# A change to a kernel

A Trainium2 kernel in raw Bass. Each change is traced through the code before it is run; then its result is given, and at the end why.

## The inputs

From the reference program:

~~~python
kernel_name = 'mk_seq_preln_d2_jaxref_r8_2ea513'
~~~

The reference program's inputs, by name, type and shape:

~~~text
L0_attn_x: float32 [2, 1024, 128]
L0_attn_Wg: float32 [128, 128]
L0_attn_bg: float32 [128]
L0_attn_Wv: float32 [128, 128]
L0_attn_bv: float32 [128]
L0_attn_Wd: float32 [128, 128]
L0_attn_bd: float32 [128]
L0_ffn_norm_scale: float32 [128]
L0_ffn_w_router: float32 [8, 128]
L0_ffn_w_up: float32 [8, 512, 128]
L0_ffn_w_down: float32 [8, 128, 256]
L1_attn_Wqkv: float32 [1536, 128]
L1_attn_Wo: float32 [128, 512]
L1_ffn_Wr: float32 [128, 8]
L1_ffn_br: float32 [8]
L1_ffn_W1: float32 [8, 128, 512]
L1_ffn_b1: float32 [8, 512]
L1_ffn_W2: float32 [8, 512, 128]
L1_ffn_b2: float32 [8, 128]
~~~

## The kernel

This version passes the check below. Parts that the changes do not touch are left out, as marked.

~~~python
import math
from contextlib import ExitStack
import concourse.bass as bass
from concourse import mybir
F32 = mybir.dt.float32
F32R = mybir.dt.float32r
BF16 = mybir.dt.bfloat16
F16 = mybir.dt.float16
U32 = mybir.dt.uint32
ALU = mybir.AluOpType
ACT = mybir.ActivationFunctionType
AX_X = mybir.AxisListType.X
P = 128
D = 128
B, T = 2, 1024
NT = B * T // P
TB = T // P
G = 512
NG = B * T // G
GB = T // G
TG = G // P
EPS_LN, EPS_RMS = 1e-5, 1e-6
NE, HID = 8, 256
HC = HID // P
NH, HD = 8, 64
NP = B * NH // 2
NHD = B * NH
FF = 512
FC = FF // P
PT_RING = 7
P32_RING = 4
VONE = HD
VREST = HD + 1
VCOLS = 2 * HD + 2
P_SCALE = 16.0
V_SCALE = 1024.0
SCORE_BANKS = (2, 3, 7)
LAG = 4
STEPS = [(g, j, max(G * g, P * j), G * (g + 1) - max(G * g, P * j)) for g in range(GB) for j in range(TG * (g + 1))]
NS = len(STEPS)
HALF = (slice(0, HD), slice(HD, 2 * HD))
SHIFT_ROW = (HD, 0)
WITH_SHIFT = (slice(0, HD + 1), slice(0, 2 * HD))
POOL_STEPS = (0, 2, 4, 6, 8)
CHUNK_ORDER = [(4, 1), (2, 0), (3, 0), (4, 0), (5, 0), (6, 1), (6, 0), (7, 0), (7, 1), (1, 0), (5, 1), (0, 0)]
CHUNKS = [(i, c, min(G, P * (i + 1) - G * c)) for i, c in CHUNK_ORDER]
NC = len(CHUNKS)
TURN_AT = 7
MAX_AT = [(1, NC - TURN_AT + k) if k < TURN_AT else (2, k - TURN_AT) for k in range(NS)]
PROJ_AT = {0: 0, 1: 1, 3: 2, 4: 3}
ROUND_AT = {4: (0, 0), 5: (0, 1), 6: (1, 0), 7: (1, 1)}
BESIDE = {
# ... lines 53 to 66 left out
def mixed_layers_kernel(nc, x, wg, wv0, wd, gate_bias, ns, wr0, wexp, wqk, wv, wo, wr1, br1, wffn, b2,
                        ident_d, mask_d, maskt_d, pe_d, iota_d, out):
    with ExitStack() as ctx:
        def sb(name, shape, dt=F32):
            return ctx.enter_context(nc.sbuf_tensor(name, shape, dt))
        def pb(name):
            return ctx.enter_context(nc.psum_tensor(name, [P, G], F32))
        def sem(name):
            return ctx.enter_context(nc.semaphore(name))
        xres = sb("xres", [P, NT, D])
        xn = sb("xn", [P, NT, D])
        xT = sb("xT", [P, B * T])
        stats = sb("stats", [P, NT, 6])
        mv = sb("mv", [P, NT, 2])
# ... lines 81 to 90 left out
        iota = sb("iota", [P, NE])
        ones = sb("ones", [P, P])
        rec_bias = sb("rec_bias", [P, 3])
        ns_sb = sb("ns_sb", [P, 1])
# ... lines 95 to 121 left out
        before = p32[:].rearrange("p a n -> p (a n)")
        w_rec = before[:, 0:3 * D].rearrange("p (w n) -> p w n", w=3)
        mask, maskt = before[:, 3 * D:3 * D + P], before[:, 3 * D + P:3 * D + 2 * P]
        wv2 = before[:, 2 * G:3 * G]
# ... lines 126 to 149 left out
        bank = [pb(f"bank{i}") for i in range(8)]
        ld_x, ld_rec, ld_w = [sem("ld_x0"), sem("ld_x1")], sem("ld_rec"), sem("ld_w")
        ld_up, ld_down = [sem("ld_up0"), sem("ld_up1")], [sem("ld_down0"), sem("ld_down1")]
        ld_ffn, ld_ffn2 = [sem("ld_ffn0"), sem("ld_ffn1")], [sem("ld_ffn20"), sem("ld_ffn21")]
        consts, narrowed = sem("consts"), sem("narrowed")
        bn = [sem(f"bn{s}") for s in range(4)]
        mvr = [sem(f"mv{s}") for s in range(4)]
# ... lines 157 to 160 left out
        xtr = [sem(f"xt{s}") for s in range(4)]
        proj0, gates = sem("proj0"), sem("gates")
        dvs, krow = sem("dvs"), sem("krow")
        scanned, back, res1 = sem("scanned"), sem("back"), sem("res1")
        wsplit, xrest = sem("wsplit"), sem("xrest")
        rms, routed, skipped = sem("rms"), sem("routed"), sem("skipped")
# ... lines 167 to 178 left out
        out_v = out.rearrange("(t p) d -> p t d", p=P)
        loads_rec = [(ident[:], ident_d), (w_rec[:, 0, :], wg), (w_rec[:, 1, :], wv0), (w_rec[:, 2, :], wd),
                     (rec_bias[:], gate_bias)]
        loads = [(ns_sb[:], ns), (wr0_sb[:], wr0), (iota[:], iota_d), (mask[:], mask_d), (maskt[:], maskt_d),
                 (pe[:], pe_d), (wqk_sb[:], wqk), (wv_sb[:], wv), (wo_sb[:], wo), (wr1_sb[:], wr1), (br1_sb[:], br1)]
        ALL_REC, ALL_W = 16 * len(loads_rec), 16 * len(loads)
# ... lines 185 to 196 left out
            def copies(pr):
                for a in range(2):
                    sp.wait_ge(hi, 4 * pr + 2 * a + 2)
                    own, other = HALF[a], HALF[1 - a]
                    sp.dma_start(qm[own, pr % 2, a, :].bitcast(F32), qs[own, pr % 2, a, :].bitcast(F32)).then_inc(dup, 16)
                    sp.dma_start(kd[other, pr % 2, a, :].bitcast(F32), kd[own, pr % 2, a, :].bitcast(F32)).then_inc(dup, 16)
            def chosen_expert(b):
                sp.wait_ge(idx, 2 * (b + 1))
                e = sp.value_load(top1i[0:1, b, 0:1], min_val=0, max_val=NE - 1)
                first, second = slice(0, FF + FC), slice(FF + FC, FF + FC + FC * D)
                sp.dma_start(wffn_sb[b][:, first], wffn[bass.ds(e, 1), :, first].rearrange("a p n -> (a p) n")).then_inc(ld_ffn[b], 16)
                sp.dma_start(wffn_sb[b][:, second], wffn[bass.ds(e, 1), :, second].rearrange("a p n -> (a p) n")).then_inc(ld_ffn2[b], 16)
                sp.dma_start(b2_sb[:, b, :], b2[bass.ds(e, 1), :]).then_inc(ld_ffn2[b], 16)
            def store(g):
                sp.wait_ge(res4, g + 1)
                sp.dma_start(out_v[:, TG * g:TG * (g + 1), :], xres[:, TG * g:TG * (g + 1), :]).then_inc(stored, 16)
# ... lines 213 to 227 left out
        def probability_rest(engine, eng, n, k, done):
            u, w = NS * n + k, STEPS[k][3]
            eng.wait_ge(ex, u + 1)
            if u >= PT_RING:
                eng.wait_ge(pv, u - PT_RING + 1)
            engine.tensor_tensor(pl[:, u % PT_RING, 0:w], p32[:, u % P32_RING, 0:w], ph[:, u % PT_RING, 0:w],
                                 ALU.subtract).then_inc(done, 1)
        def rests(n, k):
            by_pool = n * len(POOL_STEPS) + sum(s <= k for s in POOL_STEPS)
            return by_pool, NS * n + k + 1 - by_pool
        @block.gpsimd
        def _(pool):
            nc.gpsimd.memset(mhalf[:], -0.5).then_inc(consts, 1)
            nc.gpsimd.memset(ones[:], 1.0).then_inc(consts, 1)
            nc.gpsimd.memset(vals[:, :, :, VONE:VONE + 1], 1.0).then_inc(consts, 1)
            nc.gpsimd.memset(mx[:], -3.0e38).then_inc(consts, 1)
            nc.gpsimd.memset(euler[:], math.e).then_inc(consts, 1)
            pool.wait_ge(consts, 5)
            def inverse_deviation(s, b):
                t = slice(TB * b, TB * (b + 1))
                pool.wait_ge(mvr[s], TB * (b + 1))
                nc.gpsimd.tensor_scalar_add(rtmp[:, 0, t], mv[:, t, 1], EPS_LN).then_inc(ve, 1)
                veq[0] += 1
                pool.wait_ge(ve, veq[0])
                nc.gpsimd.tensor_tensor(rstd[:, t], rtmp[:, 0, t], mhalf[:, t], ALU.pow).then_inc(rs[s], 1)
                pool.wait_ge(rs[s], b + 1)
            veq = [0]
            def inverse_rms(b):
                t = slice(TB * b, TB * (b + 1))
                pool.wait_ge(mvr[1], TB * (b + 1))
                nc.gpsimd.tensor_scalar(rtmp[:, 1, t], mv[:, t, 1], 1.0 + EPS_RMS, EPS_RMS * EPS_LN, ALU.mult,
                                        ALU.add).then_inc(ve, 1)
                veq[0] += 1
                pool.wait_ge(ve, veq[0])
                nc.gpsimd.tensor_tensor(rrms[:, t], rtmp[:, 1, t], mhalf[:, t], ALU.pow).then_inc(rrmsr, 1)
                pool.wait_ge(rrmsr, b + 1)
            def second_weight(b):
                t = slice(TB * b, TB * (b + 1))
                pool.wait_ge(gapr, b + 1)
                nc.gpsimd.tensor_tensor(egap[:, t], euler[:, t], gap[:, t], ALU.pow).then_inc(egr, 1)
                pool.wait_ge(egr, b + 1)
            def value_norms():
                pool.wait_ge(ld_w, ALL_W)
                nc.gpsimd.tensor_tensor(wv2[:], wv_sb[:], wv_sb[:], ALU.mult).then_inc(wsq, 1)
            def value_scales():
                pool.wait_ge(vnp, 1)
                nc.gpsimd.tensor_tensor(vnorm[:, 1, :], vnorm[:, 0, :], mhalf[:, 0:FC], ALU.pow).then_inc(vnr, 1)
                pool.wait_ge(vnr, 1)
            def split_weights(w):
                pool.wait_ge(ld_up[w % 2], 16 * (w // 2 + 1))
                if w >= 2:
                    pool.wait_ge(up, GB * HC * (w - 1))
                whole = wexp_sb[:, w % 2, 0:2 * HID]
                nc.gpsimd.tensor_copy(wsp[:, w % 2, 0, :], whole).then_inc(wsplit, 1)
                pool.wait_ge(wsplit, 2 * w + 1)
                nc.gpsimd.tensor_tensor(wsp[:, w % 2, 1, :], whole, wsp[:, w % 2, 0, :].bitcast(F32),
                                        ALU.subtract).then_inc(wsplit, 1)
            def shift_rows():
                for i, (dst, value) in enumerate(((qm[0:HD, :, 1, :], 0.0), (kl[0:HD, :, 1, :], 0.0), (kl[0:1, :, 1, :], 1.0),
                                                  (kl[HD:HD + 1, :, 0, :], 1.0))):
                    nc.gpsimd.memset(dst.bitcast(F32), value).then_inc(krow, 1)
                    pool.wait_ge(krow, i + 1)
            inverse_deviation(0, 0)
            inverse_deviation(0, 1)
            split_weights(0)
            split_weights(1)
            shift_rows()
            value_norms()
            inverse_rms(0)
            inverse_deviation(1, 0)
            second_weight(0)
            split_weights(2)
            inverse_rms(1)
            inverse_deviation(1, 1)
            for w in range(3, 6):
                split_weights(w)
            second_weight(1)
            split_weights(6)
            value_scales()
            for w in range(7, NE + 3):
                split_weights(w)
            inverse_deviation(2, 0)
            for w in range(NE + 3, 2 * NE):
                split_weights(w)
            def key_rest(pr, a):
                pool.wait_ge(hi, 4 * pr + 2 * a + 2)
                own = HALF[a]
                nc.gpsimd.tensor_tensor(kl[own, pr % 2, a, :], qk[own, 1, :], kd[own, pr % 2, a, :].bitcast(F32),
                                        ALU.subtract).then_inc(klo, 1)
                pool.wait_ge(klo, 2 * pr + a + 1)
            key_rest(0, 0)
            key_rest(0, 1)
            inverse_deviation(2, 1)
            for n in range(NHD):
                for i, k in enumerate(POOL_STEPS):
                    probability_rest(nc.gpsimd, pool, n, k, plp)
                    pool.wait_ge(plp, rests(n, k)[0])
                    if n % 2 and i == 2 and (n + 1) // 2 < NP:
                        key_rest((n + 1) // 2, 1)
                if n % 2 == 0 and n // 2 + 1 < NP:
                    key_rest(n // 2 + 1, 0)
                if n == 11:
                    inverse_deviation(3, 0)
            inverse_deviation(3, 1)
        @block.scalar
        def _(act):
            for dst, src in loads_rec:
                act.dma_start(dst, src).then_inc(ld_rec, 16)
            for dst, src in loads:
                act.dma_start(dst, src).then_inc(ld_w, 16)
            def turn(s, g, src, scale=1.0):
                act.wait_ge(tr[s], g + 1)
                nc.scalar.activation(xT[:, G * g:G * (g + 1)], src[:], ACT.Copy, scale=scale).then_inc(xtr[s], 1)
            def scaled_turn(g):
                act.wait_ge(tr[1], g + 1)
                nc.scalar.activation(xhi[:, G * g:G * (g + 1)], bank[g % 2][:], ACT.Copy, scale=ns_sb[:, 0:1])
                turn(1, g, bank[g % 2], ns_sb[:, 0:1])
            def recurrent_gates(g):
                act.wait_ge(proj0, g + 1)
                if g >= 2:
                    act.wait_ge(scanned, g - 1)
                for w, (dst, func) in enumerate(((sig, ACT.Sigmoid), (tnh, ACT.Tanh), (dec, ACT.Sigmoid))):
                    nc.scalar.activation(dst[:, g % 2, :], bank[2 + w][:], func,
                                         bias=rec_bias[:, w:w + 1]).then_inc(gates, 1)
            def expert(w):
                for u in range(w * GB * HC, (w + 1) * GB * HC):
                    act.wait_ge(up, u + 1)
                    if u >= 2:
                        act.wait_ge(hd, u - 1)
                    nc.scalar.activation(silu[:, u % 2, :], bank[2 + 2 * (u % 2)][:], ACT.Silu).then_inc(si, 1)
            def values(t, src):
                act.wait_ge(vp, t + 1)
                nc.scalar.copy(vals[:, t, :, 0:HD], src[:].rearrange("p (h d) -> p h d", h=NH)).then_inc(vhr, 1)
            def out_turn(t, src):
                act.wait_ge(ot, t + 1)
                if t >= 2:
                    act.wait_ge(yo, t - 1)
                nc.scalar.copy(attT[:, t % 2].rearrange("p c n -> p (c n)"), src[:]).then_inc(otr, 1)
            def ffn_turn(g, src):
                act.wait_ge(tr[3], g + 1)
                nc.scalar.activation(xT[:, G * g:G * (g + 1)], src[:], ACT.Copy,
                                     accum_out=tok_sum[:, g:g + 1]).then_inc(xtr[3], 1)
            def ffn_up(u, src):
                g, c = u // FC, u % FC
                b = g // GB
                act.wait_ge(ld_ffn[b], 16)
                act.wait_ge(h2, u + 1)
                if g >= 2:
                    act.wait_ge(y2, g - 1)
                nc.scalar.activation(hid2[:, g % 2, c, :], src[:], ACT.Relu,
                                     bias=wffn_sb[b][:, FF + c:FF + c + 1]).then_inc(h2r, 1)
            act.wait_ge(ld_rec, ALL_REC)
            turn(0, 0, bank[0])
            turn(0, 1, bank[1])
            recurrent_gates(0)
            recurrent_gates(1)
            turn(0, 2, bank[0])
            turn(0, 3, bank[1])
            recurrent_gates(2)
            recurrent_gates(3)
            act.wait_ge(ld_w, ALL_W)
            scaled_turn(0)
            scaled_turn(1)
            for w in range(3):
                expert(w)
            scaled_turn(2)
            scaled_turn(3)
            nc.scalar.copy(identb[:], ident[:]).then_inc(narrowed, 1)
            nc.scalar.copy(maskb[:], mask[:]).then_inc(narrowed, 1)
            nc.scalar.copy(masktb[:], maskt[:]).then_inc(narrowed, 1)
            for w in range(3, NE + 3):
                expert(w)
            turn(2, 0, bank[0])
            turn(2, 1, bank[1])
            for w in range(NE + 3, 2 * NE):
                expert(w)
            def round_half(pr, a, r):
                act.wait_ge(qkd, 4 * pr + 2 * r + 2)
                if pr:
                    act.wait_ge(st, NS * 2 * (pr - 1) + 1)
                dst = (qs, kd)[r]
                nc.scalar.copy(dst[HALF[a], pr % 2, a, :], qk[HALF[a], r, :]).then_inc(hi, 1)
            for a in range(2):
                for r in range(2):
                    round_half(0, a, r)
            for t in range(TB):
                values(t, bank[2 + t % 4])
            for n in range(NHD):
                for k, (g, j, q0, w) in enumerate(STEPS):
                    u = NS * n + k
                    act.wait_ge(st, u + 1)
                    if u >= PT_RING:
                        act.wait_ge(pv, u - PT_RING + 1)
                    if u >= P32_RING:
                        by_pool, by_vector = rests(*divmod(u - P32_RING, NS))
                        if (u - P32_RING) % NS in POOL_STEPS:
                            act.wait_ge(plp, by_pool)
                        else:
                            act.wait_ge(pld, by_vector)
                    nc.scalar.activation(ph[:, u % PT_RING, 0:w], bank[SCORE_BANKS[u % 3]][:, 0:w], ACT.Exp,
                                         scale=HD ** -0.5)
                    nc.scalar.activation(p32[:, u % P32_RING, 0:w], bank[SCORE_BANKS[u % 3]][:, 0:w], ACT.Exp,
                                         scale=HD ** -0.5).then_inc(ex, 1)
                    if n % 2 == 0 and n // 2 + 1 < NP and k in ROUND_AT:
                        round_half(n // 2 + 1, *ROUND_AT[k])
                    work, i = BESIDE.get(n, {}).get(k, ("", 0))
                    if work == "turn":
                        turn(2, i, bank[6])
                    elif work == "values":
                        values(i, bank[6])
                    elif work == "out_turn":
                        out_turn(i, bank[6])
                    elif work == "ffn_turn":
# ... lines 441 to 450 left out
        def _(dve):
            links = [0]
            def link(ins):
                links[0] += 1
                ins.then_inc(dvs, 1)
                dve.wait_ge(dvs, links[0])
            def tile_stats(s, tiles):
                for t in tiles:
                    nc.vector.bn_stats(stats[:, t, :], xres[:, t, :]).then_inc(bn[s], 1)
            def tile_moments(s, tiles):
                dve.wait_ge(bn[s], tiles.stop)
                for t in tiles:
                    nc.vector.bn_aggr(mv[:, t, :], stats[:, t, :]).then_inc(mvr[s], 1)
            def norm_stats(s, b):
                tile_stats(s, range(TB * b, TB * (b + 1)))
                tile_moments(s, range(TB * b, TB * (b + 1)))
            def norm_apply(s, b):
                dve.wait_ge(rs[s], b + 1)
                dve.wait_ge(mvr[s], TB * (b + 1))
                for t in range(TB * b, TB * (b + 1)):
                    nc.vector.tensor_scalar(xn[:, t, :], xres[:, t, :], mv[:, t, 0:1], rstd[:, t:t + 1],
                                            ALU.subtract, ALU.mult).then_inc(xnr[s], 1)
            def residual(g, src, ready, value, done):
                dve.wait_ge(ready, value)
                tg = slice(TG * g, TG * (g + 1))
                nc.vector.tensor_tensor(xres[:, tg, :], xres[:, tg, :], src[:].rearrange("p (t d) -> p t d", t=TG),
                                        ALU.add).then_inc(done, 1)
            def scan(g):
                dve.wait_ge(gates, 3 * (g + 1))
                if g >= 2:
                    dve.wait_ge(scanned, g - 1)
                nc.vector.tensor_tensor(scan_in[:, g % 2, :], sig[:, g % 2, :], tnh[:, g % 2, :], ALU.mult).then_inc(dvs, 1)
                nc.vector.tensor_scalar(dec[:, g % 2, :], dec[:, g % 2, :], 0.998, 0.001, ALU.mult, ALU.add).then_inc(dvs, 1)
                links[0] += 2
                dve.wait_ge(dvs, links[0])
                if g % GB:
                    dve.wait_ge(scanned, g)
                first = 0.0 if g % GB == 0 else hT[:, G * g - 1:G * g]
                nc.vector.tensor_tensor_scan(hT[:, G * g:G * (g + 1)], dec[:, g % 2, :], scan_in[:, g % 2, :], first,
                                             ALU.mult, ALU.add).then_inc(scanned, 1)
            def rms_apply(b):
                dve.wait_ge(rrmsr, b + 1)
                for t in range(TB * b, TB * (b + 1)):
                    nc.vector.tensor_scalar(xrms[:, t, :], xres[:, t, :], mv[:, t, 0:1], rrms[:, t:t + 1],
                                            ALU.subtract, ALU.mult).then_inc(rms, 1)
            def skip(b):
                norm_apply(1, b)
                dve.wait_ge(xnr[1], TB * (b + 1))
                dve.wait_ge(rms, TB * (b + 1))
                tb = slice(TB * b, TB * (b + 1))
                nc.vector.tensor_tensor(xres[:, tb, :], xres[:, tb, :], xn[:, tb, :], ALU.add).then_inc(skipped, 1)
            def token_rest(g):
                dve.wait_ge(xtr[1], g + 1)
                tok = slice(G * g, G * (g + 1))
                nc.vector.tensor_tensor(xlo[:, tok], xT[:, tok], xhi[:, tok].bitcast(F32), ALU.subtract).then_inc(xrest, 1)
            def route(b):
                tb = slice(TB * b, TB * (b + 1))
                dve.wait_ge(rout, b + 1)
                nc.vector.tensor_copy(scores[:, tb, :], bank[0][:, 0:TB * NE].rearrange("p (t e) -> p t e", t=TB)).then_inc(routed, 1)
                dve.wait_ge(routed, b + 1)
                for t in range(TB * b, TB * (b + 1)):
                    ins = nc.vector.max(top[:, t, :], scores[:, t, :])
                link(ins)
                nc.vector.tensor_tensor(gap[:, tb], top[:, tb, 1], top[:, tb, 0], ALU.subtract).then_inc(gapr, 1)
                for t in range(TB * b, TB * (b + 1)):
                    ins = nc.vector.max_index(topi[:, t, :], top[:, t, :], scores[:, t, :])
                link(ins)
                link(nc.vector.tensor_copy(topf[:, tb, :], topi[:, tb, 0:2]))
                for r in range(2):
                    ins = nc.vector.tensor_tensor(chosen[:, r, tb], iota[:].unsqueeze(1).to_broadcast([P, TB, NE]),
                                                  topf[:, tb, r:r + 1].to_broadcast([P, TB, NE]), ALU.is_equal)
                dve.wait_ge(egr, b + 1)
                link(nc.vector.tensor_scalar(prob[:, 1, tb], egap[:, tb], 1.0, None, ALU.add))
                link(nc.vector.reciprocal(prob[:, 0, tb], prob[:, 1, tb]))
                link(nc.vector.tensor_tensor(prob[:, 1, tb], prob[:, 0, tb], egap[:, tb], ALU.mult))
                for r in range(2):
                    ins = nc.vector.tensor_tensor(chosen[:, r, tb], chosen[:, r, tb],
                                                  prob[:, r, tb].unsqueeze(2).to_broadcast([P, TB, NE]), ALU.mult)
                link(ins)
                nc.vector.tensor_tensor(cw[:, tb], chosen[:, 0, tb], chosen[:, 1, tb], ALU.add).then_inc(cwr, 1)
            def combine(v):
                w, g = v // GB, v // (NE * GB) * GB + v % GB
                dve.wait_ge(dn, v + 1)
                if w % NE == 0:
                    dve.wait_ge(cwr, w // NE + 1)
                    dve.wait_ge(skipped, w // NE + 1)
                else:
                    dve.wait_ge(cmb, v - GB + 1)
                for i in range(TG):
                    t = TG * g + i
                    ins = nc.vector.scalar_tensor_tensor(xres[:, t, :], bank[6 + v % 2][:, D * i:D * (i + 1)],
                                                         cw[:, t, w % NE:w % NE + 1], xres[:, t, :], ALU.mult, ALU.add)
                ins.then_inc(cmb, 1)
            def expert(w):
                for v in range(w * GB, (w + 1) * GB):
                    for u in range(v * HC, (v + 1) * HC):
                        dve.wait_ge(si, u + 1)
                        if u >= 4:
                            dve.wait_ge(dn, u // HC - 1)
                        nc.vector.tensor_tensor(hid[:, u % 4, :], bank[3 + 2 * (u % 2)][:], silu[:, u % 2, :],
                                                ALU.mult).then_inc(hd, 1)
                    if v:
                        combine(v - 1)
            for b in range(B):
                dve.wait_ge(ld_x[b], 16 * GB)
                norm_stats(0, b)
                if b:
                    norm_apply(0, b - 1)
            norm_apply(0, B - 1)
            scan(0)
            scan(1)
            for g in range(GB):
                residual(g, bank[g % 2], back, g + 1, res1)
            dve.wait_ge(res1, GB)
            norm_stats(1, 0)
            scan(2)
            scan(3)
            rms_apply(0)
            for g in range(GB, NG):
                residual(g, bank[6 + g % 2], back, g + 1, res1)
            token_rest(0)
            token_rest(1)
            skip(0)
            route(0)
            expert(0)
            dve.wait_ge(res1, NG)
            norm_stats(1, 1)
            expert(1)
            rms_apply(1)
            expert(2)
            skip(1)
            expert(3)
            token_rest(2)
            token_rest(3)
            expert(4)
            route(1)
            for w in range(5, NE + 1):
                expert(w)
                if w == 5:
                    dve.wait_ge(consts, 5)
                    dve.wait_ge(ld_w, ALL_W)
                    dve.wait_ge(vn, 1)
                    nc.vector.tensor_scalar(vnorm[:, 0, :], bank[1][:, 0:FC], D / V_SCALE ** 2, 1e-30, ALU.mult,
                                            ALU.add).then_inc(vnp, 1)
                elif w == 6:
                    dve.wait_ge(vnr, 1)
                    for c in range(FC):
                        ins = nc.vector.tensor_scalar(wv2[:, P * c:P * (c + 1)], ident[:], vnorm[:, 1, c:c + 1], None, ALU.mult)
                    ins.then_inc(vdg, 1)
                    link(nc.vector.reciprocal(vnorm[:, 2, :], vnorm[:, 1, :]))
                    for c in range(FC):
                        ins = nc.vector.tensor_scalar(wo_sb[:, c, :], wo_sb[:, c, :], vnorm[:, 2, c:c + 1], None, ALU.mult)
                    ins.then_inc(wor, 1)
                elif w == 7:
                    dve.wait_ge(vbc, 1)
                    nc.vector.tensor_tensor(wv_sb[:], wv_sb[:], bank[1][:], ALU.mult).then_inc(wvr, 1)
            dve.wait_ge(cmb, NE * GB)
            norm_stats(2, 0)
            expert(NE + 1)
            norm_apply(2, 0)
            for w in range(NE + 2, 2 * NE):
                expert(w)
            combine(2 * NE * GB - 1)
            def evacuate(pr, r):
                dve.wait_ge(pj, 4 * pr + r + 1)
                if pr:
                    dve.wait_ge(hi, 4 * pr)
                    dve.wait_ge(qlo, 2 * pr)
                    dve.wait_ge(klo, 2 * pr)
                half = slice(G * (r % 2), G * (r % 2 + 1))
                nc.vector.tensor_tensor(qk[:, r // 2, half], bank[6 if pr else 2 + r][:], pe[:, half], ALU.add).then_inc(qkd, 1)
            def query_rest(pr, a):
                dve.wait_ge(hi, 4 * pr + 2 * a + 1)
                own, other = HALF[a], HALF[1 - a]
                nc.vector.tensor_tensor(qs[other, pr % 2, a, :], qk[own, 0, :], qs[own, pr % 2, a, :].bitcast(F32),
                                        ALU.subtract).then_inc(qlo, 1)
            def max_chunk(n, m):
                i, c, w = CHUNKS[m]
                dve.wait_ge(mp, NC * n + m + 1)
                nc.vector.tensor_reduce(mx[:, n % 2, i, c:c + 1], bank[(NC * n + m) % 2][:, 0:w], AX_X,
                                        ALU.max).then_inc(mr, 1)
            def max_final(n):
                dve.wait_ge(mr, NC * (n + 1))
                nc.vector.tensor_reduce(mfin[:, n % 2, :], mx[:, n % 2], AX_X, ALU.max).then_inc(mf, 1)
            def max_row(n):
                dve.wait_ge(mt, n + 1)
                if n >= 2:
                    dve.wait_ge(mrow, 16 * (n - 1))
                nc.vector.tensor_scalar(nmt[:, n % 2, :], bank[6][0:TB, 0:P], -1.0,
                                        HD ** 0.5 * math.log(P_SCALE), ALU.mult, ALU.add).then_inc(nm, 1)
            def normalise(n, g):
                b, h = n // NH, n % NH
                dve.wait_ge(pv, NS * n + (TG if g == 0 else NS))
                o = bank[4 + g][:, 0:TG * (HD + 1)].rearrange("p (t d) -> p t d", t=TG)
                nc.vector.reciprocal(rden[:, g, :], o[:, :, HD]).then_inc(den, 1)
                dve.wait_ge(den, 2 * n + g + 1)
                nc.vector.tensor_tensor(att[:, TB * b + TG * g:TB * b + TG * (g + 1), HD * h:HD * (h + 1)], o[:, :, 0:HD],
                                        rden[:, g, :].unsqueeze(2).to_broadcast([P, TG, HD]), ALU.mult).then_inc(on, 1)
            def out_add(t, src):
                dve.wait_ge(yo, t + 1)
                nc.vector.tensor_tensor(xres[:, t, :], xres[:, t, :], src, ALU.add).then_inc(res3, 1)
            def best_expert(b):
                dve.wait_ge(xtr[3], GB * (b + 1))
                link(nc.vector.tensor_tensor(mean_sb[:, b:b + 1], tok_sum[:, GB * b:GB * b + 1],
                                             tok_sum[:, GB * b + 1:GB * b + 2], ALU.add))
                nc.vector.tensor_scalar(mean_sb[:, b:b + 1], mean_sb[:, b:b + 1], 1.0 / T, None, ALU.mult).then_inc(mnr, 1)
                dve.wait_ge(sc, b + 1)
                link(nc.vector.tensor_tensor(sc1[:, b, :], bank[6][0:1, 0:NE], br1_sb[:], ALU.add))
                nc.vector.max(top1[:, b, :], sc1[:, b, :]).then_inc(idx, 1)
                dve.wait_ge(idx, 2 * b + 1)
                nc.vector.max_index(top1i[:, b, :], top1[:, b, :], sc1[:, b, :]).then_inc(idx, 1)
            def value_rest(t, src):
                dve.wait_ge(vhr, t + 1)
                nc.vector.tensor_tensor(vals[:, t, :, VREST:VREST + HD], src[:].rearrange("p (h d) -> p h d", h=NH),
                                        vals[:, t, :, 0:HD], ALU.subtract).then_inc(vr, 1)
            for r in range(4):
                evacuate(0, r)
            query_rest(0, 0)
            query_rest(0, 1)
            for t in range(TB):
                value_rest(t, bank[2 + t % 4])
                if t >= 3:
                    max_chunk(0, 2 * (t - 3))
                    max_chunk(0, 2 * (t - 3) + 1)
            for m in range(10, NC):
                max_chunk(0, m)
            max_final(0)
            max_row(0)
            for m in range(NC - TURN_AT):
                max_chunk(1, m)
            dve.wait_ge(cmb, 2 * NE * GB)
            norm_stats(2, 1)
            for n in range(NHD):
                pr = n // 2 + 1
                nxt = n % 2 == 0 and pr < NP
                for k in range(NS):
                    ahead, m = MAX_AT[k]
                    if n + ahead < NHD and k < TURN_AT:
                        max_chunk(n + ahead, m)
                    if n + 1 < NHD:
                        if k == TURN_AT:
                            max_final(n + 1)
                        if k == TURN_AT + 1:
                            max_row(n + 1)
                    if n + ahead < NHD and k >= TURN_AT:
                        max_chunk(n + ahead, m)
                    if nxt and k in PROJ_AT:
                        evacuate(pr, PROJ_AT[k])
                    if k and k - 1 not in POOL_STEPS:
                        probability_rest(nc.vector, dve, n, k - 1, pld)
                    elif k == 0 and n and NS - 1 not in POOL_STEPS:
                        probability_rest(nc.vector, dve, n - 1, NS - 1, pld)
                    if nxt and k in (9, 11):
                        query_rest(pr, (k - 9) // 2)
                    if k == TG - 1 + LAG:
                        normalise(n, 0)
                    if k == LAG - 1 and n:
                        normalise(n - 1, 1)
                    work, i = BESIDE.get(n, {}).get(k, ("", 0))
                    if work == "values":
                        value_rest(i, bank[6])
                    elif work == "out":
                        out_add(i, bank[6][:, 0:D])
                    elif work == "ffn_scores":
                        best_expert(i)
                    elif work == "ffn_down" and i % TG == TG - 1:
                        residual(i // TG, bank[6], y2, i // TG + 1, res4)
                    if (n, k) == (0, 10):
                        norm_apply(2, 1)
                    if (n, k) == (11, 8):
                        dve.wait_ge(res3, TB)
                        norm_stats(3, 0)
                    if (n, k) == (12, 3):
                        norm_apply(3, 0)
            if NS - 1 not in POOL_STEPS:
                probability_rest(nc.vector, dve, NHD - 1, NS - 1, pld)
            normalise(NHD - 1, 1)
            for g in range(GB, NG):
                residual(g, bank[2 + g % 2], yo, TG * (g + 1), res3)
                dve.wait_ge(res3, TB + g - GB + 1)
                tile_stats(3, range(TG * g, TG * (g + 1)))
            tile_moments(3, range(TB, NT))
            norm_apply(3, 1)
            best_expert(1)
            for g in range(GB, NG):
                residual(g, bank[2 + g % 2], y2, g + 1, res4)
        @block.tensor
        def _(pe_):
            mm = nc.tensor.matmul
            def turn(s, g, src, dst):
                for i in range(TG):
                    t = TG * g + i
                    ins = nc.tensor.transpose(dst[:, P * i:P * (i + 1)], src[:, t, :], ident[:])
                ins.then_inc(tr[s], 1)
            def project0(g):
                pe_.wait_ge(xtr[0], g + 1)
                if g:
                    pe_.wait_ge(gates, 3 * g)
                for w in range(3):
                    ins = mm(bank[2 + w][:], w_rec[:, w, :], xT[:, G * g:G * (g + 1)], start=True, stop=True)
                ins.then_inc(proj0, 1)
            def turn_back(g, dst):
                pe_.wait_ge(scanned, g + 1)
                for i in range(TG):
                    t = TG * g + i
                    ins = nc.tensor.transpose(dst[:, P * i:P * (i + 1)], hT[:, P * t:P * (t + 1)], ident[:])
                ins.then_inc(back, 1)
            def turn1(g):
                pe_.wait_ge(rms, TG * (g + 1))
                pe_.wait_ge(res1, g + 1)
                turn(1, g, xrms, bank[g % 2])
            def route(b):
                pe_.wait_ge(xtr[1], GB * (b + 1))
                for t in range(TB):
                    tok = T * b + P * t
                    ins = mm(bank[0][:, NE * t:NE * (t + 1)], xT[:, tok:tok + P], wr0_sb[:], start=True, stop=True)
                ins.then_inc(rout, 1)
            pe_.wait_ge(ld_rec, ALL_REC)
            for b in range(B):
                for g in range(GB * b, GB * (b + 1)):
                    pe_.wait_ge(xnr[0], TG * (g + 1))
                    if b:
                        pe_.wait_ge(xtr[0], g - 1)
                    turn(0, g, xn, bank[g % 2])
                for g in range(GB * b, GB * (b + 1)):
                    project0(g)
            pe_.wait_ge(xtr[0], NG)
            turn_back(0, bank[0])
            turn_back(1, bank[1])
            turn_back(2, bank[6])
            turn_back(3, bank[7])
            turn1(0)
            turn1(1)
            pe_.wait_ge(ld_w, ALL_W)
            route(0)
            def expert_down(v):
                w = v // GB
                pe_.wait_ge(hd, HC * (v + 1))
                pe_.wait_ge(ld_down[w % 2], 16 * (w // 2 + 1))
                if v >= 2:
                    pe_.wait_ge(cmb, v - 1)
                for c in range(HC):
                    for i in range(TG):
                        ins = mm(bank[6 + v % 2][:, D * i:D * (i + 1)], hid[:, (HC * v + c) % 4, P * i:P * (i + 1)],
                                 wexp_sb[:, w % 2, 2 * HID + D * c:2 * HID + D * (c + 1)],
                                 start=(c == 0 and i == 0), stop=(c == HC - 1), skip_group_check=True)
                ins.then_inc(dn, 1)
            def expert(w):
                pe_.wait_ge(wsplit, 2 * (w + 1))
                if w % NE == 0:
                    pe_.wait_ge(xrest, GB * (w // NE + 1))
                for v in range(w * GB, (w + 1) * GB):
                    g = w // NE * GB + v % GB
                    for c in range(HC):
                        u = v * HC + c
                        if u >= 2:
                            pe_.wait_ge(hd, u - 1)
                        for r in range(2):
                            f = HID * (1 - r) + P * c
                            dst, tok = bank[2 + 2 * (u % 2) + r][:], slice(G * g, G * (g + 1))
                            rounded, rest = wsp[:, w % 2, 0, f:f + P], wsp[:, w % 2, 1, f:f + P]
                            mm(dst, rounded, xhi[:, tok], start=True, stop=False)
                            mm(dst, rounded, xlo[:, tok], start=False, stop=False)
                            ins = mm(dst, rest, xhi[:, tok], start=False, stop=True)
                        ins.then_inc(up, 1)
                    if v:
                        expert_down(v - 1)
            pe_.wait_ge(gates, 3 * NG)
            pe_.wait_ge(res1, NG)
            for w in range(3):
                expert(w)
            pe_.wait_ge(routed, 1)
            turn1(2)
            turn1(3)
            expert(3)
            route(1)
            for w in range(4, NE + 3):
                expert(w)
                if w == 4:
                    pe_.wait_ge(wsq, 1)
                    pe_.wait_ge(consts, 5)
                    pe_.wait_ge(xtr[1], NG)
                    for c in range(FC):
                        ins = mm(bank[1][:, c:c + 1], wv2[:, P * c:P * (c + 1)], ones[:, 0:1], start=True, stop=True)
                    ins.then_inc(vn, 1)
                elif w == 6:
                    pe_.wait_ge(vdg, 1)
                    for c in range(FC):
                        ins = mm(bank[1][:, P * c:P * (c + 1)], ones[:], wv2[:, P * c:P * (c + 1)], start=True, stop=True)
                    ins.then_inc(vbc, 1)
            pe_.wait_ge(routed, 2)
            pe_.wait_ge(wvr, 1)
            for g in range(GB):
                pe_.wait_ge(xnr[2], TG * (g + 1))
                turn(2, g, xn, bank[g % 2])
            for w in range(NE + 3, 2 * NE):
                expert(w)
            expert_down(2 * NE * GB - 1)
            def values(t, dst):
                mm(dst[:], xT[:, P * t:P * (t + 1)], wv_sb[:], start=True, stop=True).then_inc(vp, 1)
            last = []
            def shared_bank(work, i):
                if last:
                    before, n = last.pop()
                    if before == "project":
                        pe_.wait_ge(qkd, n + 1)
                    elif before == "max_turn":
                        pe_.wait_ge(nm, n + 1)
                    elif before == "turn":
                        pe_.wait_ge(xtr[2], n + 1)
                    elif before == "values":
                        pe_.wait_ge(vr, n + 1)
                    elif before == "out_turn":
                        pe_.wait_ge(otr, n + 1)
                    elif before == "out":
                        pe_.wait_ge(res3, n + 1)
                    elif before == "ffn_turn":
                        pe_.wait_ge(xtr[3], n + 1)
                    elif before == "ffn_scores":
                        pe_.wait_ge(idx, 2 * n + 1)
                    elif before == "ffn_up":
# ... lines 872 to 875 left out
            def project(pr, r):
                b, col = pr // (NH // 2), P * (r // 2)
                dst = bank[6 if pr else 2 + r]
                if pr:
                    shared_bank("project", 4 * pr + r)
                tok = T * b + G * (r % 2)
                mm(dst[:], wqk_sb[:, pr % (NH // 2), col:col + P], xT[:, tok:tok + G], start=True, stop=True).then_inc(pj, 1)
            def max_chunk(n, m):
                i, c, w = CHUNKS[m]
# ... lines 885 to 890 left out
                if u >= 2:
                    pe_.wait_ge(mr, u - 1)
                ins = mm(bank[u % 2][:, 0:w], qs[own, pr % 2, a, P * i:P * (i + 1)],
                         kd[own, pr % 2, a, G * c:G * c + w], start=True, stop=True)
                if last:
                    ins = mm(bank[u % 2][:, w - P:w], identb[:], maskb[:], start=False, stop=True, skip_group_check=True)
                ins.then_inc(mp, 1)
            def max_turn(n):
                pe_.wait_ge(mf, n + 1)
                shared_bank("max_turn", n)
                nc.tensor.transpose(bank[6][0:TB, 0:P], mfin[:, n % 2, :], ident[:]).then_inc(mt, 1)
            def score(n, k):
# ... lines 903 to 915 left out
                keys, queries, rows = slice(P * j, P * (j + 1)), slice(q0, q0 + w), WITH_SHIFT[a]
                mm(dst[:, 0:w], kd[:, pr % 2, a, keys], qs[:, pr % 2, a, queries], start=True, stop=False)
                ins = mm(dst[:, 0:w], kl[rows, pr % 2, a, keys], qm[rows, pr % 2, a, queries], start=False, stop=True)
                if diag:
                    ins = mm(dst[:, 0:P], identb[:], masktb[:], start=False, stop=True, skip_group_check=True)
                ins.then_inc(st, 1)
            def weigh(n, k):
# ... lines 923 to 933 left out
                for i in range(w // P):
# ... lines 935 to 937 left out
                    v = vals[:, TB * b + j, h, :]
                    mm(dst, rounded, v[:, 0:HD + 1], start=(j == 0 and i == 0), stop=False, skip_group_check=True)
                    mm(dst[:, 0:HD], rounded, v[:, VREST:VREST + HD], start=False, stop=False, skip_group_check=True)
                    ins = mm(dst, rest, v[:, 0:HD + 1], start=False, stop=(j == TG * g + at), skip_group_check=True)
                ins.then_inc(pv, 1)
            def out_turn(t, dst):
                for c in range(FC):
                    ins = nc.tensor.transpose(dst[:, P * c:P * (c + 1)], att[:, t, P * c:P * (c + 1)], ident[:])
                ins.then_inc(ot, 1)
            def out_project(t, dst):
                pe_.wait_ge(otr, t + 1)
                pe_.wait_ge(wor, 1)
                for c in range(FC):
                    ins = mm(dst, attT[:, t % 2, c, :], wo_sb[:, c, :], start=(c == 0), stop=(c == FC - 1))
                ins.then_inc(yo, 1)
            def ffn_scores(b):
                pe_.wait_ge(mnr, b + 1)
                mm(bank[6][0:1, 0:NE], mean_sb[:, b:b + 1], wr1_sb[:], start=True, stop=True).then_inc(sc, 1)
            def ffn_up(u, dst):
                g, c = u // FC, u % FC
                b = g // GB
                pe_.wait_ge(ld_ffn[b], 16)
                mm(dst[:], wffn_sb[b][:, P * c:P * (c + 1)], xT[:, G * g:G * (g + 1)], start=True, stop=True).then_inc(h2, 1)
            def ffn_down(t, bank_):
                g, i = t // TG, t % TG
                b = g // GB
                pe_.wait_ge(h2r, FC * (g + 1))
                pe_.wait_ge(ld_ffn2[b], 32)
                dst = bank_[:, D * i:D * (i + 1)]
                for c in range(FC):
                    mm(dst, hid2[:, g % 2, c, P * i:P * (i + 1)], wffn_sb[b][:, FF + FC + D * c:FF + FC + D * (c + 1)],
                       start=(c == 0), stop=False)
                ins = mm(dst, ones[0:1, :], b2_sb[:, b, :], start=False, stop=True)
                if i == TG - 1:
                    ins.then_inc(y2, 1)
            pe_.wait_ge(hd, 2 * NE * GB * HC)
            for r in range(4):
                project(0, r)
            pe_.wait_ge(consts, 5)
            pe_.wait_ge(narrowed, 3)
            pe_.wait_ge(krow, 4)
# ... lines 979 to 1060 left out
def kernel(L0_attn_x, L0_attn_Wg, L0_attn_bg, L0_attn_Wv, L0_attn_bv, L0_attn_Wd, L0_attn_bd, L0_ffn_norm_scale,
# ... lines 1062 to 1066 left out
    def arr(a):
        return np.ascontiguousarray(np.asarray(a))
# ... lines 1069 to 1080 left out
    arrays = {
# ... lines 1082 to 1090 left out
        "iota_d": np.tile(np.arange(NE, dtype=np.float32), (P, 1)),
# ... lines 1092 to 1094 left out
    args = [nc.dram_tensor(k, v.shape, mybir.dt.from_np(v.dtype), kind="ExternalInput").ap() for k, v in arrays.items()]
    args.append(nc.dram_tensor("out", (B * T, D), F32, kind="ExternalOutput").ap())
# ... lines 1097 to 1100 left out
~~~

## The check

Each version is built for the chip and then run in the instruction-level simulator with its race detector on. The run must end, and the outputs must be finite and agree with the reference within bounds. A version can fail by a data race, a semaphore race, a deadlock, NaN or inf, wrong values, a read of memory that it has not written, or a refusal by the build. The simulator fills memory that was never written with NaN and refuses most reads of bytes that still belong to an earlier tile.

## Change 1, to the kernel above

~~~diff
--- before.py
+++ after.py
@@ -347,7 +347,7 @@
                 if g >= 2:
                     act.wait_ge(scanned, g - 1)
                 for w, (dst, func) in enumerate(((sig, ACT.Sigmoid), (tnh, ACT.Tanh), (dec, ACT.Sigmoid))):
-                    nc.scalar.activation(dst[:, g % 2, :], bank[2 + w][:], func,
+                    nc.scalar.activation(dst[:, g % 2, :], bank[2 + 3 * (g % 2) + w][:], func,
                                          bias=rec_bias[:, w:w + 1]).then_inc(gates, 1)
             def expert(w):
                 for u in range(w * GB * HC, (w + 1) * GB * HC):
@@ -742,12 +742,15 @@
                     t = TG * g + i
                     ins = nc.tensor.transpose(dst[:, P * i:P * (i + 1)], src[:, t, :], ident[:])
                 ins.then_inc(tr[s], 1)
+            def warm(n):
+                for _ in range(n):
+                    mm(bank[5][:, 0:P], ones[:], ones[:], start=True, stop=True)
             def project0(g):
                 pe_.wait_ge(xtr[0], g + 1)
-                if g:
-                    pe_.wait_ge(gates, 3 * g)
+                if g >= 2:
+                    pe_.wait_ge(gates, 3 * (g - 1))
                 for w in range(3):
-                    ins = mm(bank[2 + w][:], w_rec[:, w, :], xT[:, G * g:G * (g + 1)], start=True, stop=True)
+                    ins = mm(bank[2 + 3 * (g % 2) + w][:], w_rec[:, w, :], xT[:, G * g:G * (g + 1)], start=True, stop=True)
                 ins.then_inc(proj0, 1)
             def turn_back(g, dst):
                 pe_.wait_ge(scanned, g + 1)
@@ -765,6 +768,8 @@
                     tok = T * b + P * t
                     ins = mm(bank[0][:, NE * t:NE * (t + 1)], xT[:, tok:tok + P], wr0_sb[:], start=True, stop=True)
                 ins.then_inc(rout, 1)
+            pe_.wait_ge(consts, 5)
+            warm(24)
             pe_.wait_ge(ld_rec, ALL_REC)
             for b in range(B):
                 for g in range(GB * b, GB * (b + 1)):
~~~

### Trace

1. The diff, hunk by hunk.
- Hunk 1, ScalarE `recurrent_gates`: the PSUM source moves from `bank[2 + w]` to `bank[2 + 3 * (g % 2) + w]`, so even g uses banks 2, 3, 4 and odd g uses 5, 6, 7. The semaphore `gates` and the slots `sig`, `tnh`, `dec` stay.
- Hunk 2, TensorE: new `warm(n)` writes `bank[5][:, 0:P]` from `ones`. `project0` takes the same bank formula, and its wait changes from `gates >= 3*g` for g >= 1 to `gates >= 3*(g-1)` for g >= 2.
- Hunk 3, TensorE start: `pe_.wait_ge(consts, 5)` and `warm(24)` before the `ld_rec` wait.

2. `warm`: names, operands and data. `mm` is bound at the top of the same function. `ones` is `[P, P]` F32, and `ones[:]` already serves as a stationary operand in the `vbc` matmul. The output is 128 partitions by 128 fp32 columns, 512 bytes, within one 2 KiB bank. Could `ones` be unwritten? Pool issues five memsets, each with `.then_inc(consts, 1)`, and the wait is for all five, so the memset of `ones` has landed. The later `consts` waits are also for 5, and no other printed line increments it. Closed.

3. Can the new early wait on `consts` block? Pool's memsets come first on its queue, with no wait ahead of them, and need nothing from TensorE. No cycle arises.

4. Bank 5 after the warm matmuls. The next writer is `project0(1)`, w = 0, with `start=True`, on the same engine. The Trainium skill's tensor-engine page states that matmuls start and complete in program order, so the 24 warm writes finish before it. Its `start=True` also clears the written bits over the bank, so no warm sum leaks into the gates. ScalarE reads bank 5 only after `proj0 >= 2`. Closed.

5. `project0` by hand.
- g = 0: waits `xtr[0] >= 1`, writes banks 2, 3, 4, and `proj0` becomes 1.
- g = 1: waits `xtr[0] >= 2`, writes 5, 6, 7, and `proj0` becomes 2. No gates wait is needed, since only `warm` touched these banks earlier.
- g = 2: waits `gates >= 3` and writes 2, 3, 4. ScalarE is FIFO and increments once per activation, so a value of 3 means that the three reads of g = 0 are done.
- g = 3: waits `gates >= 6` and writes 5, 6, 7. The three reads of g = 1 are done.
Reader side: `act.wait_ge(proj0, g + 1)` matches, because the increment sits on the third matmul. The reuse inside the projection phase is ordered.

6. SBUF slots `sig`, `tnh`, `dec` at `g % 2`. `recurrent_gates(2)` waits `scanned >= 1` and `recurrent_gates(3)` waits `scanned >= 2`; those lines are unchanged. `xT` is written in disjoint columns per g, and each `project0(g)` waits for its own. Nothing new there.

7. Who else uses banks 5, 6 and 7 next? After the projections TensorE runs `pe_.wait_ge(xtr[0], NG)`, `turn_back(0, bank[0])`, `turn_back(1, bank[1])`, `turn_back(2, bank[6])`, `turn_back(3, bank[7])`. Before the change banks 6 and 7 had no projection in them. Now ScalarE reads bank 6 for the tanh of g = 3 (w = 1) and bank 7 for the sigmoid of g = 3 (w = 2).

8. Bank 7: `turn_back(3)` waits `scanned >= 4`. The fourth `scanned` increment is `scan(3)`, which waits `gates >= 12`. All three reads of g = 3 are therefore complete before bank 7 is overwritten. Ordered.

9. Bank 6: is the tanh read of g = 3 finished before `turn_back(2, bank[6])` writes? `turn_back(2)` waits `pe_.wait_ge(scanned, 3)`. The third increment is `scan(2)`, which waits `dve.wait_ge(gates, 9)`. Nine counts g = 0, 1, 2 only; the reads of g = 3 raise `gates` to 10, 11 and 12, and the tanh read is number 11.
Other chains into that write:
- TensorE's own earlier gates waits stop at 6, in `project0(3)`.
- `xtr[0] >= 4` comes from `turn(0, 3, bank[1])`, which ScalarE issues before `recurrent_gates(2)`, hence before the tanh read.
- VectorE before `scan(2)`: `residual(0)` and `residual(1)` wait `back`, from TensorE; `norm_stats(1, 0)` waits `res1` and `bn[1]`, its own counts. None depends on `recurrent_gates(3)`.
- The wait `pe_.wait_ge(gates, 3 * NG)` stands later, before the experts, after `turn_back(2)` has been issued.
So nothing orders the ScalarE read of bank 6 against the TensorE transposes into bank 6.

10. Is the overlap possible on some schedule? `recurrent_gates(3)` can start after `scanned >= 2` and `proj0 >= 4`. TensorE can reach `turn_back(2)` after `scan(2)`, needing 9 gates. If ScalarE is still in the g = 3 group of activations, the transposes overwrite all 512 columns of bank 6 under the tanh, in all quadrants. The PSUM page calls such same-bank access by TensorE and ScalarE a collision. In ordinary timing VectorE has two residuals and eight `bn_stats` plus `bn_aggr` before `scan(2)`, so the read probably finishes first and the values may well be right; the absence of ordering remains and a race detector that follows semaphores meets it.

11. Bank 5 and the rest. The next writer of bank 5 is `expert(0)` at odd u, after `gates >= 12`. Banks 2, 3 and 4 are covered by the same wait. Banks 6 and 7 in `expert_down` also come after that wait. Deadlock: every wait changed by the diff is weaker or equal except `consts`, which closes in step 3. No semaphore has a changed increment. No new space is taken.

12. Forecast. The names, operands, `consts` wait, bank 5 reuse and projection waits hold. The one fault is bank 6: `turn_back(2)` is ordered after gate 9, while the g = 3 tanh read is gate 11. It is a write-after-read between TensorE and ScalarE on one PSUM bank, unordered on every schedule, though the overlap in time is only possible. A data race is the expected first failure; a pass is the alternative if the detector judges by actual overlap alone.

Verdict before the run: it fails with a data race (chance of passing: 12 in 100).

### Result

The version failed with a data race.

~~~text
PsumBankConflict: PSUM bank conflict (core 0): PE WRITE(bank6) and the earlier Activation READ(bank6) both use PSUM bank 6, partitions 0-31, and nothing orders them: the earlier instruction is Activation instruction #31 and engine PE is only synchronized with Activation instructions through #29.
Prior Instruction I-817 : ACT Activation out=[dt.float32@att_set+1536:[[8192, 128], [1, 512]]] in=[dt.float32@bank6_set:[[512, 128], [1, 512]], dt.float32@rec_bias_set+1:[[3, 128], [1, 1]], 1, 0] func=ActivationFunctionType.Tanh  update:S[gates]++1
Current Instruction I-4249 :  PE Matmult wait:S[scanned]>=3 out=[dt.float32@bank6_set:[[512, 128], [1, 128]]] in=[dt.float32@ident_set:[[128, 128], [1, 128]], dt.float32@att_set+5120:[[8192, 128], [1, 128]]] start_tensor_calc=True stop_tensor_calc=True is_transpose=True tile_size=(128, 128) tile_position=(0, 0) 
~~~

## Trying a fix

Step 9 found this. The message's TensorE write is `turn_back(2, bank[6])`, held only by `scanned` >= 3. Activation #31 is the g = 3 tanh, gate 11; synchronization through #29 is gate 9. A repair must make TensorE wait for gate 11 or later before that first transpose.

~~~diff
--- before.py
+++ after.py
@@ -783,4 +783,5 @@
             turn_back(0, bank[0])
             turn_back(1, bank[1])
+            pe_.wait_ge(gates, 3 * NG)
             turn_back(2, bank[6])
             turn_back(3, bank[7])
~~~

At `gates` >= 12 all ScalarE projection reads are complete, so banks 6 and 7 are both free. The wait cannot close a cycle: `recurrent_gates(3)` needs `proj0` >= 4, already issued by TensorE, and `scanned` >= 2, which VectorE reaches before its first residual. The counts stay unchanged, and the later equal wait is harmless. The remaining risk is an unseen conflict elsewhere that this first message hid, which the printed bank users do not suggest. Chance of passing: 95 in 100.

The patched version passed the check.

The pass confirms that waiting for all 12 gates orders the tanh read before the bank 6 write; the patched version was not run on a chip. The patch cures the fault, one gate beyond the 11 needed, and gives up overlap of `turn_back(2)` with the g = 3 gate reads. The sentence "A repair must make TensorE wait for gate 11 or later" is too strong: `turn_back(2)` and its `residual` could use bank 2, whose last projection read is gate 7, which `scanned` >= 3 already covers.

## Why change 1 failed

TensorE may write a quadrant of a PSUM bank only after a wait that covers ScalarE's last read of it. The message reports that this order is missing for bank 6, and the Trainium skill's PSUM page calls an overlap in one bank and quadrant a collision. Before the change the projections stayed in banks 2, 3 and 4, so bank 6 had no gate reader. A chip would collide if the two overlap in time; whether they would is not run.

The trace in hindsight. Step 9 decided it and holds. Step 11's "Every wait changed by the diff is weaker or equal except `consts`" also holds: the gates waits for g = 1, 2 and 3 went from 3, 6 and 9 to none, 3 and 6. Step 8's clearing of bank 7 stands in the code; the first run stopped at bank 6, and in the patched version the added wait covers bank 7 as well, so neither run tests that step alone. Step 12's doubt about a detector that needs real overlap is settled: the message objects to missing order. Step 10's guess that the read would finish first in ordinary timing is not run.

To carry over. When a change double-buffers work across more PSUM banks, list every later writer of the newly used banks and check that a wait, or a chain of waits, orders it after the last new reader, not just after the previous group's.
